# A change to a kernel

A Trainium2 kernel in raw Bass. Each change is traced through the code before it is run; then its result is given, and at the end why.

## The inputs

The reference program's inputs, by name, type and shape:

~~~text
L0_attn_a_x: float32 [4, 512, 256]
L0_attn_a_qkv_w: float32 [16, 48]
L0_attn_a_conv_w0: float32 [8, 1, 3, 3]
L0_attn_a_conv_b0: float32 [8]
L0_attn_a_conv_w1: float32 [8, 1, 3, 3]
L0_attn_a_conv_b1: float32 [8]
L0_attn_a_proj_w: float32 [16, 16]
L0_attn_a_proj_b: float32 [16]
L0_attn_a_ln_w: float32 [16]
L0_attn_a_ln_b: float32 [16]
L0_attn_b_w_qkv: float32 [768, 256]
L0_attn_b_b_qkv: float32 [768]
L0_ffn_gate_W_packed: int32 [2048, 128]
L0_ffn_gate_scales: float32 [2048, 8]
L0_ffn_up_W_packed: int32 [2048, 128]
L0_ffn_up_scales: float32 [2048, 8]
L0_ffn_down_W_packed: int32 [256, 1024]
L0_ffn_down_scales: float32 [256, 64]
~~~

## The kernel

This version passes the check below. Parts that the changes do not touch are left out, as marked.

~~~python
from contextlib import ExitStack
import numpy as np
import concourse.bass as bass
from concourse import mybir
P = 128
B, ROWS, D = 4, 512, 256
RT = ROWS // P
KT = D // P
CH = 16
HCH = CH // 2
WIN = 8
HALVES = D // (WIN * CH)
WG = RT * HALVES
BLK = WIN * HCH
F = 2048
NCH = F // P
QB = 32
NH, HD = 16, 16
HG = P // HD
OW = 64
OUT = 2 * (HD + 1)
PR = 3
EPS = 1e-5
NEG = -1e30
X_EXP = 11
W_EXP = 12
I_EXP = -8
WB_EXP = 6
MAX_EXP = 8
C_ID, C_MQK, C_MKQ, C_COS, C_SIN = 0, 128, 256, 384, 896
C_BOTH = 1408
C_ALL = C_BOTH + OUT
QK_STRIP = {3: (0, 512), 2: (512, 384), 0: (896, 128), 1: (1024, 256)}
KQ_STRIP = {0: (0, 512), 1: (512, 384), 3: (896, 128), 2: (1024, 256)}
STRIPS = 1280
TAKEN = (1, 3, 3, 4)
MATRICES = ("gate", "up", "down")
SIGNALS = """
# ... lines 39 to 57 left out
def program(nc, x, a_qkv_blocks, a_shifted_blocks, a_proj_blocks, a_taps, a_conv_bias, a_proj_w, a_rows,
# ... lines 59 to 61 left out
    ALU = mybir.AluOpType
    ACT = mybir.ActivationFunctionType
    AX = mybir.AxisListType
    ctx = ExitStack()
    with ctx:
        def sb(name, shape, dt=f32):
            return ctx.enter_context(nc.sbuf_tensor(name, shape, dt))
        s = {}
        for name in SIGNALS:
            s[name] = ctx.enter_context(nc.semaphore(name))
# ... lines 72 to 106 left out
        X, xn = (row_memory[:, n * RT * D:(n + 1) * RT * D].rearrange("p (j d) -> p j d", j=RT) for n in range(2))
# ... lines 108 to 114 left out
        arena = sb("arena", [P, 16384])
# ... lines 116 to 130 left out
        banks = ctx.enter_context(nc.psum_tensor("banks", [P, 8, 512], f32))
        def bank(i, n=1):
            return banks[:, i:i + n, :].rearrange("p a b -> p (a b)")
        def chain(eng, sem):
            count = [0]
            def link(ins):
                count[0] += 1
                ins.then_inc(sem, 1)
                eng.wait_ge(sem, count[0])
            return link
        def ln_gather(dve, link):
            for j in range(RT):
                ins = nc.vector.bn_aggr(mv[:, j, :], stats[:, j, :])
            link(ins)
            nc.vector.tensor_scalar(veps[:], mv[:, :, 1], EPS, 2.0 ** (-2 * X_EXP), ALU.add, ALU.mult
                                    ).then_inc(s["var_ready"], 1)
        def ln_root(pool):
            pool.wait_ge(s["var_ready"], 1)
            nc.gpsimd.tensor_tensor(rstd[:], veps[:], half_neg[:, 0:RT], ALU.pow).then_inc(s["rstd_ready"], 1)
        def ln_apply(dve, src):
            dve.wait_ge(s["rstd_ready"], 1)
            for j in range(RT):
                nc.vector.tensor_scalar(xn[:, j, :], src[:, j, :], mv[:, j, 0:1], rstd[:, j:j + 1],
                                        ALU.subtract, ALU.mult).then_inc(s["xn_ready"], 1)
        def keep_clock(o, count):
            for _ in range(count):
                nc.tensor.matmul(o, w_hi[0][:, 0:P], w_hi[0][:, 0:ROWS], start=True, stop=True)
        def transpose_rows(pe, columns, wait_products):
            keep_clock(bank(0), wait_products)
            for j in range(RT):
                pe.wait_ge(s["xn_ready"], j + 1)
                for kt in range(KT):
                    ins = nc.tensor.transpose(bank(6 + kt)[:, j * P:(j + 1) * P], columns(xn[:, j, :], kt), ident)
            ins.then_inc(s["xt_ready"], 1)
            keep_clock(bank(0), 3)
# ... lines 166 to 179 left out
        R = 3
# ... lines 181 to 188 left out
        LAG = 2
# ... lines 190 to 199 left out
        def window_view(t, br, which=None):
            v = t[:, :, which, :] if which is not None else t.rearrange("p a b c -> p a (b c)")
            v = v.rearrange("p a (b c) -> p a b c", c=HCH)
            return v if br == 0 else v.rearrange("p a b c -> p b a c")
        A_STEPS = 16
# ... lines 205 to 220 left out
        def a_qk_products(pool, br, gs):
            q, k = (window_view(qkv[br], br, w) for w in range(2))
            for g in gs:
                if br:
                    pool.wait_ge(s["a_qk_summed"], g // 2 + 1)
                nc.gpsimd.tensor_tensor(
                    prod[:, g, :].rearrange("p (i j c) -> p i j c", i=WIN, j=WIN),
                    q[:, g].unsqueeze(2).broadcast_to([P, WIN, WIN, HCH]),
                    k[:, g].unsqueeze(1).broadcast_to([P, WIN, WIN, HCH]), ALU.mult
                ).then_inc(s["a_qk_ready"], 1)
        def a_av_products(eng, br, gs, ready):
            v = window_view(qkv[br], br, 2)
            for g in gs:
                if br:
                    eng.wait_ge(s["a_av_summed"], g // 2 + 1)
                (nc.gpsimd if ready == "a_av_ready" else nc.vector).tensor_tensor(
                    prod[:, g, :].rearrange("p (i c j) -> p i c j", i=WIN, j=WIN),
                    score[br][:, g].unsqueeze(2).broadcast_to([P, WIN, HCH, WIN]),
                    v[:, g].rearrange("p j c -> p c j").unsqueeze(1).broadcast_to([P, WIN, HCH, WIN]),
                    ALU.mult).then_inc(s[ready], 1)
# ... lines 241 to 365 left out
        def a_qk_sums(dve, link, br, n):
            dve.wait_ge(s["a_qk_ready"], WG * br + 2 * n + 2)
            nc.vector.tensor_reduce(score[br][:, 2 * n:2 * n + 2].rearrange("p g i j -> p (g i j)"),
                                    prod[:, 2 * n:2 * n + 2].rearrange("p g (s c) -> p (g s) c", c=HCH),
                                    AX.X, ALU.add).then_inc(s["a_qk_summed"], 1)
        def a_score_shift(dve, link, br):
            dve.wait_ge(s["a_qk_summed"], 4 * (br + 1))
            s64 = score[br][:].rearrange("p g i j -> p (g i) j")
            link(nc.vector.tensor_reduce(smx[:], s64, AX.X, ALU.max))
            nc.vector.tensor_tensor(s64, s64, smx[:].unsqueeze(2).broadcast_to([P, WG * WIN, WIN]),
                                    ALU.subtract).then_inc(s["a_score_shifted"], 1)
        def a_prob_sums(dve, link, br):
            dve.wait_ge(s["a_exp2_ready" if br else "a_exp_ready"], 1)
            r = rsum[br][:].rearrange("p g i -> p (g i)")
            link(nc.vector.tensor_reduce(r, score[br][:].rearrange("p g i j -> p (g i) j"), AX.X, ALU.add))
            link(nc.vector.reciprocal(r, r))
        def a_av_sums(dve, link, br, n):
            o = window_view(xbr[br], br)
            dve.wait_ge(s["a_av_ready"], 6 * br + (2, 3, 5, 6)[n])
            if n % 2:
                dve.wait_ge(s["a_av_own_ready"], 2 * br + n // 2 + 1)
            for g in (2 * n, 2 * n + 1):
                ins = nc.vector.tensor_reduce(
                    o[:, g], prod[:, g, :].rearrange("p (i c j) -> p i c j", c=HCH, j=WIN), AX.X, ALU.add)
            ins.then_inc(s["a_av_summed"], 1)
        def a_branch_end(dve, link, br):
            o = window_view(xbr[br], br)
            dve.wait_ge(s["a_av_summed"], 4 * (br + 1))
            link(nc.vector.tensor_tensor(o, o, rsum[br][:].unsqueeze(3).broadcast_to([P, WG, WIN, HCH]), ALU.mult))
            nc.vector.tensor_tensor(o, o, window_view(qkv[br], br, 3), ALU.add).then_inc(s["a_branch_ready"], 1)
        def a_vector(dve, link, stage, i):
            full = [P, RT * CH, CH]
            a3 = att.rearrange("p (t c) -> p t c", c=CH)
            if stage == 0:
                if i == 0:
# ... lines 401 to 406 left out
                    link(ins)
                    nc.vector.tensor_scalar(a_veps[:], a_mv[:, :, 1], EPS, None, ALU.add
                                            ).then_inc(s["a_var_ready"], 1)
                if i == 2:
                    dve.wait_ge(s["a_rstd_ready"], 1)
                    for j in range(RT):
                        ins = nc.vector.tensor_scalar(xna[:, j, :], xa[:, j, :], a_mv[:, j, 0:1],
                                                      a_rstd[:, j:j + 1], ALU.subtract, ALU.mult)
                    ins.then_inc(s["a_xn_ready"], 1)
                if 7 <= i < 11:
# ... lines 417 to 423 left out
                if i == 15:
                    a_score_shift(dve, link, 1)
            else:
                if i == 0:
                    a_av_products(dve, 0, (3, 7), "a_av_own_ready")
# ... lines 429 to 441 left out
                if i == 11:
                    for m in range(2):
                        dve.wait_ge(s["a_proj_ready"], 2)
                        ins = nc.vector.tensor_tensor(
                            a3[:, 32 * m:32 * m + 32], bank(6 + m).rearrange("p (t c) -> p t c", c=CH),
                            pb_.unsqueeze(1).broadcast_to([P, 32, CH]), ALU.add)
                    ins.then_inc(s["a_centered"], 1)
                if i == 12:
                    dve.wait_ge(s["a_sq_ready"], 1)
                    link(nc.vector.tensor_reduce(v16[:], att2.rearrange("p (t c) -> p t c", c=CH), AX.X, ALU.add))
                    link(nc.vector.tensor_scalar(v16[:], v16[:], 1.0 / CH, EPS, ALU.mult, ALU.add))
                    link(nc.vector.tensor_scalar(r16[:].bitcast(i32), v16[:].bitcast(i32), 1, None,
                                                 ALU.logical_shift_right))
                    link(nc.vector.tensor_scalar(r16[:].bitcast(i32), r16[:].bitcast(i32), -1.0, float(0x5F3759DF),
                                                 ALU.mult, ALU.add))
                for _ in range({12: 1, 13: 2}.get(i, 0)):
                    link(nc.vector.scalar_tensor_tensor(t16[:], r16[:], -0.5, r16[:], ALU.mult, ALU.mult))
                    link(nc.vector.tensor_tensor(t16[:], t16[:], v16[:], ALU.mult))
                    link(nc.vector.scalar_tensor_tensor(r16[:], t16[:], 1.5, r16[:], ALU.add, ALU.mult))
                if i == 13:
                    link(nc.vector.tensor_tensor(a3, a3, r16[:].unsqueeze(2).broadcast_to(full), ALU.mult))
                if i == 14:
                    link(nc.vector.tensor_tensor(a3, a3, lw.unsqueeze(1).broadcast_to(full), ALU.mult))
                if i == 14:
                    for j in range(RT):
                        nc.vector.tensor_tensor(
                            tok.rearrange("p (j c w) -> p j w c", j=RT, c=CH)[:, j],
                            att.rearrange("p (j w c) -> p j w c", j=RT, c=CH)[:, j],
                            xna[:, j, :].rearrange("p (w c) -> p w c", c=CH), ALU.add
                        ).then_inc(s["a_tok_ready"], 1)
        arena_at[0] = 0
# ... lines 473 to 479 left out
        CODES_AT = {(0, 0): 0, (0, 3): 1, (0, 10): 2}
        BITS_AT = {(0, 1): 0, (0, 4): 1, (0, 12): 2}
        VALUES_AT = {(0, 2): 0, (0, 8): 1, (1, 3): 2}
        SCALE_AT = {(0, 0): 0, (0, 3): 1, (0, 8): 2}
        HIGH_AT = {(0, 2): 0, (0, 8): 1, (1, 3): 2}
        LOW_AT = {(0, 3): 0, (0, 13): 1, (1, 5): 2}
        def weights_vector(dve, link, at):
# ... lines 487 to 496 left out
            if at in VALUES_AT:
# ... lines 498 to 503 left out
                for nib in range(2):
                    if m < 2:
# ... lines 506 to 508 left out
                        for e in range(2):
                            ins = nc.vector.tensor_tensor(o[:, :, e], v[:, :, e], g[:, :, e], ALU.mult)
                    else:
                        o = wf.rearrange("p (c e h) -> p c e h", e=2, h=D)[:, :, nib]
                        v = val.rearrange("p (c h e) -> p e c h", e=2, h=D)[:, nib]
# ... lines 514 to 516 left out
        def prepare(b):
            with nc.Block() as block:
                @block.sync
                def _(sp):
                    def load_matrix(m):
                        w, sc = ((gate_words, gate_scale_t), (up_words, up_scale_t), (down_words, down_scale_t))[m]
                        words_in, scale_in = s[MATRICES[m] + "_words_in"], s[MATRICES[m] + "_scale_in"]
                        if m < 2:
                            sp.dma_start(words[m % 2], w).then_inc(words_in, 16)
                            sp.dma_start(scale[m % 2], sc.unsqueeze(1).broadcast_to([D // QB, QB // 2, F])
                                         ).then_inc(scale_in, 16)
                        else:
                            for c in range(F // D):
                                sp.dma_start(scale[m % 2][:, c * D:(c + 1) * D],
                                             sc[8 * c:8 * c + 8].unsqueeze(1).broadcast_to([8, QB // 2, D])
                                             ).then_inc(scale_in, 16)
                            sp.dma_start(words[m % 2].rearrange("p (c h) -> p c h", h=D),
                                         w.rearrange("(c p) h -> p c h", p=P)).then_inc(words_in, 16)
                    def attn_a(dst, src):
                        sp.dma_start(dst, src).then_inc(s["attn_a_weights_in"], 16)
                    def attn_b(dst, src):
                        sp.dma_start(dst, src).then_inc(s["attn_b_weights_in"], 16)
# ... lines 539 to 550 left out
                    attn_a(conv[:].rearrange("p a b c -> p (a b c)"),
                           a_taps.unsqueeze(0).broadcast_to([P, 2 * 3 * HCH]))
                    attn_a(conv_bias[:], a_conv_bias)
                    attn_a(proj[:], a_proj_w)
                    attn_a(a_row[:].rearrange("p a b -> p (a b)"), a_rows.unsqueeze(0).broadcast_to([P, 3 * CH]))
                    load_matrix(1)
                    attn_b(bqk[:].rearrange("p a b c -> p (a b c)"), b_bias_t)
                    attn_b(bv[:].rearrange("p a b -> p (a b)"), bv_row.unsqueeze(0).broadcast_to([P, NH * HD]))
                    sp.wait_ge(s["weight_f32_ready"], 1)
                    load_matrix(2)
# ... lines 561 to 568 left out
                def _(pool):
# ... lines 570 to 574 left out
                    def between(at):
                        if at in LOW_AT:
                            m = LOW_AT[at]
                            pool.wait_ge(s["weight_hi_ready"], m + 1)
                            nc.gpsimd.tensor_tensor(w_lo[m][:], wf, w_hi[m][:], ALU.subtract
                                                    ).then_inc(s["weight_lo_ready"], 1)
                    pool.wait_ge(s["scale_max_ready"], 1)
# ... lines 582 to 588 left out
                    for i in range(A_STEPS):
                        a_gpsimd(pool, 1, i)
                        between((1, i))
                        if i == 7:
                            pool.wait_ge(s["wb_hi_ready"], 1)
                            nc.gpsimd.tensor_tensor(wb_parts[1], wb32, wb_parts[0], ALU.subtract
                                                    ).then_inc(s["wb_lo_ready"], 1)
                @block.scalar
                def _(act):
                    def between(at):
                        if at in SCALE_AT:
                            m = SCALE_AT[at]
                            act.wait_ge(s["scale_factor_ready"], 1)
                            act.wait_ge(s[MATRICES[m] + "_scale_in"], 16 if m < 2 else 16 * (F // D))
                            nc.scalar.activation(scale[m % 2], scale[m % 2], ACT.Copy, scale=rpow2[:, m:m + 1]
                                                 ).then_inc(s["scale_scaled"], 1)
                        if at in HIGH_AT:
                            m = HIGH_AT[at]
                            act.wait_ge(s["weight_f32_ready"], m + 1)
                            nc.scalar.activation(w_hi[m][:], wf, ACT.Copy).then_inc(s["weight_hi_ready"], 1)
# ... lines 609 to 622 left out
                def _(pe):
                    pe.wait_ge(s["conv_bias_ready"], 1)
                    pe.wait_ge(s["attn_a_weights_in"], 16 * 8)
                    nc.tensor.matmul(bank(0)[:, 0:CH], conv_bias_wide[:], proj[:], start=True, stop=True
                                     ).then_inc(s["conv_bias_projected"], 1)
                    pe.wait_ge(s["consts_in"], 16)
                    pe.wait_ge(s["blocks_ready"], 1)
                    for i in range(A_STEPS):
                        a_tensor(pe, 0, i)
                    pe.wait_ge(s["a_qkv_out"], WG)
                    for i in range(A_STEPS):
                        a_tensor(pe, 1, i)
                @block.vector
                def _(dve):
# ... lines 637 to 643 left out
                    link(nc.vector.tensor_scalar(pow2[:].bitcast(i32), gmax[:].bitcast(i32), 0x7F800000, None,
                                                 ALU.bitwise_and))
                    link(nc.vector.reciprocal(rpow2[:], pow2[:]))
                    nc.vector.tensor_scalar(rpow2[:], rpow2[:], 2.0 ** (W_EXP + 14), None, ALU.mult
                                            ).then_inc(s["scale_factor_ready"], 1)
                    weights_vector(dve, link, (0, 0))
                    dve.wait_ge(s["attn_a_weights_in"], 16 * 8)
                    for tap in range(3):
                        taps = [conv[:, br, tap, :].unsqueeze(1).broadcast_to([P, WIN, HCH]) for br in range(2)]
                        nc.vector.tensor_tensor(bd2[:, 3 + tap], bd2[:, 2], taps[1], ALU.mult)
                        ins = nc.vector.tensor_tensor(shifted[:, tap], shifted[:, tap], taps[0], ALU.mult)
                    link(ins)
                    nc.vector.tensor_copy(conv_bias_wide[:], conv_bias[:].broadcast_to([CH, P])
                                          ).then_inc(s["conv_bias_ready"], 1)
                    link(nc.vector.tensor_tensor(bd1[:, 3], shifted[:, 0], shifted[:, 1], ALU.add))
                    nc.vector.tensor_tensor(bd1[:, 3], bd1[:, 3], shifted[:, 2], ALU.add
                                            ).then_inc(s["blocks_ready"], 1)
                    for i in range(1, A_STEPS):
                        a_vector(dve, link, 0, i)
                        weights_vector(dve, link, (0, i))
                    dve.wait_ge(s["conv_bias_projected"], 1)
                    link(nc.vector.tensor_tensor(pb_, pb_, bank(0)[:, 0:CH], ALU.add))
                    for rows, w, mean in ((bdp[:], WIN, centre[:]),
                                          (pb_.unsqueeze(1), 1, centre[:, 0:1])):
                        n = rows.shape[0]
                        link(nc.vector.tensor_reduce(mean, rows, AX.X, ALU.add))
                        link(nc.vector.tensor_scalar(mean, mean, -1.0 / CH, None, ALU.mult))
                        link(nc.vector.tensor_tensor(rows, rows, mean.unsqueeze(2).broadcast_to([n, w, CH]), ALU.add))
                    dve.wait_ge(s["consts_in"], 16)
                    nc.vector.tensor_copy(masks[:, 0, :], ident)
# ... lines 674 to 688 left out
        def feed_forward(b, stage, next_b):
            last = stage == 1
            side = next_b is not None
            with nc.Block() as block:
                @block.sync
                def _(sp):
                    if side:
                        a_sync(sp, stage, next_b, True)
                    if last:
                        sp.wait_ge(s["f_done"], RT)
                        sp.dma_start(out[bass.ds(b, 1)].rearrange("o (j p) w -> p (o j) w", p=P), xn
                                     ).then_inc(s["x_out_stored"], 16)
                        if not side:
                            sp.wait_ge(s["x_out_stored"], 16)
                @block.gpsimd
                def _(pool):
                    ln_root(pool)
                    for i in range(NCH):
                        pool.wait_ge(s["inter_hi_ready"], i + 1)
                        if i >= R:
                            pool.wait_ge(s["down_used"], i - R + 1)
                        nc.gpsimd.tensor_tensor(il[i % R], inter[i % R], ih[i % R], ALU.subtract
                                                ).then_inc(s["inter_lo_ready"], 1)
                        if side:
                            a_gpsimd(pool, stage, i)
# ... lines 714 to 718 left out
                    def square(i):
                        act.wait_ge(s["gate_ready"], i + 1)
                        if i >= 2:
                            act.wait_ge(s["cubic_ready"], i - 1)
                        nc.scalar.activation(sq[i % 2], bank(i % 2), ACT.Square, scale=c_sq[:, 0:1]
                                             ).then_inc(s["square_ready"], 1)
# ... lines 725 to 743 left out
                def _(pe):
                    transpose_rows(pe, lambda r, kt: r.rearrange("p (m k) -> p k m", k=KT)[:, kt],
                                   12 if stage == 0 else 6)
                    def hidden(m, i, o):
                        n = 0
                        for w, xx, ready in ((w_hi[m], xh, "xt_evacuated"), (w_lo[m], xh, None),
                                             (w_hi[m], xl, "xt_lo_ready")):
                            for kt in range(KT):
                                if i == m == 0 and ready:
                                    pe.wait_ge(s[ready], kt + 1)
                                c = kt * F + i * P
                                ins = nc.tensor.matmul(o, w[:, c:c + P], xx[:, kt, :],
                                                       start=n == 0, stop=n == 3 * KT - 1)
                                n += 1
                        return ins
                    def down(i):
                        c = i * D
                        pe.wait_ge(s["inter_hi_ready"], i + 1)
                        for n, (w, v) in enumerate(((w_hi[2], ih), (w_lo[2], ih), (w_hi[2], il))):
                            if n == 2:
                                pe.wait_ge(s["inter_lo_ready"], i + 1)
                            for ht in range(KT):
                                ins = nc.tensor.matmul(bank(4 + ht), w[:, c + ht * P:c + (ht + 1) * P], v[i % R],
                                                       start=i == 0 and n == 0, stop=i == NCH - 1 and n == 2)
                        ins.then_inc(s["down_used"], 1)
                    for i in range(NCH + LAG):
# ... lines 770 to 774 left out
                        if i >= LAG:
                            down(i - LAG)
                        if side and i < A_STEPS:
                            a_tensor(pe, stage, i)
                    pe.wait_ge(s["down_out"], 1)
# ... lines 780 to 786 left out
                def _(dve):
                    link = chain(dve, s["dve_chain"])
                    if stage == 0:
                        dve.wait_ge(s["a_back"], 16)
                        for j in range(RT):
                            nc.vector.tensor_tensor(X[:, j], xa[:, j], a_back[:, j], ALU.add
                                                    ).then_inc(s["x_taken"], 1)
                        for j in range(RT):
# ... lines 795 to 801 left out
                    for kt in range(KT):
                        dve.wait_ge(s["xt_evacuated"], kt + 1)
                        nc.vector.tensor_tensor(xl[:, kt, :], bank(6 + kt), xh[:, kt, :], ALU.subtract
                                                ).then_inc(s["xt_lo_ready"], 1)
                    def cubic(i):
                        dve.wait_ge(s["square_ready"], i + 1)
                        if i >= 2:
                            dve.wait_ge(s["tanh_ready"], i - 1)
                        nc.vector.scalar_tensor_tensor(cub[i % 2], sq[i % 2], 1.0, bank(i % 2), ALU.add, ALU.mult
                                                       ).then_inc(s["cubic_ready"], 1)
                    cubic(0)
                    for i in range(NCH):
                        dve.wait_ge(s["tanh_ready"], i + 1)
                        link(nc.vector.scalar_tensor_tensor(gl[i % 2], th[i % 2], 1.0, bank(i % 2),
                                                            ALU.add, ALU.mult))
                        dve.wait_ge(s["up_ready"], i + 1)
                        if i >= R:
                            dve.wait_ge(s["inter_lo_ready"], i - R + 1)
                        nc.vector.scalar_tensor_tensor(inter[i % R], gl[i % 2],
                                                       0.5 * 2.0 ** (I_EXP - 2 * (X_EXP + W_EXP)),
                                                       bank(2 + i % 2), ALU.mult, ALU.mult
                                                       ).then_inc(s["inter_ready"], 1)
                        if i + 1 < NCH:
                            cubic(i + 1)
                        if side:
                            a_vector(dve, link, stage, i)
                    dve.wait_ge(s["down_used"], NCH)
                    nc.vector.tensor_scalar(yt[:, 1, :], bank(5), c_dn[:, 0:1], None, ALU.mult
                                            ).then_inc(s["down_out_v"], 1)
                    for j in range(RT):
                        dve.wait_ge(s["down_t_ready"], j + 1)
                        nc.vector.tensor_tensor((xn if last else X)[:, j], X[:, j], bank(j)[:, 0:D], ALU.add
                                                ).then_inc(s["f_done"], 1)
                        if stage == 0 and j:
                            dve.wait_ge(s["f_done"], j)
                            nc.vector.bn_stats(stats[:, j - 1, :], X[:, j - 1, :])
                    if stage == 0:
                        dve.wait_ge(s["f_done"], RT)
                        link(nc.vector.bn_stats(stats[:, RT - 1, :], X[:, RT - 1, :]))
            nc.all_engine_barrier(sems_to_clear=all_signals if stage == 0 or not side else stage_signals)
        arena_at[0] = 0
        qs = part([66, NH, ROWS], f16)
        ks = part([66, NH, ROWS], f16)
        heads_at = arena_at[0]
        qf = part([P, 4, ROWS])
        rsin = part([P, 4, ROWS])
        rh = part([P, 4, ROWS], f16)
        rl = part([P, 4, ROWS], f16)
        vf = part([P, RT, NH, HD])
        arena_at[0] = heads_at
        pt = [part([P, STRIPS]) for _ in range(PR)]
        ph = [part([P, STRIPS], f16) for _ in range(PR)]
        pl = [part([P, STRIPS], f16) for _ in range(PR)]
        ot = [row_memory[:, 2 * RT * D + n * ROWS:2 * RT * D + (n + 1) * ROWS] for n in range(2)]
        nmax = sb("nmax", [P, NH * RT])
        mxh = sb("mxh", [2 * RT, 2, 2, P], f16)
        rec = sb("rec", [P, RT, 2])
        osc = sb("osc", [P, RT, 2, HD])
        ring = 3
        steps = NH + 4
        LEAD = 4
        def act_strips(n):
            return 896 if n < NH - LEAD else 896
        def pool_strips(n):
            return 1152 if n < NH - LEAD else 896
        def max_bank(q):
            return bank(6 + q) if q < 2 else bank(2)[:, 256:]
        def score_base(n):
            return ring * (n % 2) if n < LEAD else 0
        def attention_b():
            with nc.Block() as block:
                @block.sync
                def _(sp):
                    sp.dma_start(ks[64:66], ring_rows).then_inc(s["b_max_row_in"], 16)
                    def spill_out(t):
                        g, which = divmod(t, 2)
                        for lo, src, ready in ((0, rh, "b_hi_ready"), (1, rl, "b_lo_ready")):
                            sp.wait_ge(s[ready], t + 1)
                            sp.dma_start(spill[which, HG * g:HG * g + HG, lo], src[:, t, :]
                                         ).then_inc(s[f"b_spilled{t}"], 16)
                    def stack(t):
                        g, which = divmod(t, 2)
                        heads = slice(HG * g, HG * g + HG)
                        sp.wait_ge(s[f"b_spilled{t}"], 32)
                        stacked = s[f"b_stacked{g}"]
                        both = spill[which, heads].rearrange("n l c r -> (l c) n r")
                        dst = (qs, ks)[which]
                        sp.dma_start(dst[0:2 * HD, heads, :], both).then_inc(stacked, 16)
                        if which:
                            sp.dma_start(dst[2 * HD:4 * HD, heads, :], both).then_inc(stacked, 16)
                        else:
                            for c, lo in ((2, 1), (3, 0)):
                                sp.dma_start(dst[HD * c:HD * c + HD, heads, :],
                                             spill[which, heads, lo].rearrange("n c r -> c n r")
                                             ).then_inc(stacked, 16)
                    spill_out(0)
                    spill_out(1)
                    stack(0)
                    stack(1)
                    spill_out(2)
                    spill_out(3)
                    stack(2)
                    stack(3)
                    for q in range(NH // 2):
                        max_in = s[f"b_max_in{q % 2}"]
                        if q >= 2:
                            sp.wait_ge(max_in, 32 * (q // 2))
                        for lo in range(2):
                            sp.wait_ge(s["b_max_lo"] if lo else s["b_max_hi"], q + 1)
                            sp.dma_start(qs[64 + lo:65 + lo, 2 * q:2 * q + 2, :].rearrange(
                                "o n (t r) -> o (n t) r", r=P), mxh[:, q % 2, lo, :]).then_inc(max_in, 16)
                @block.gpsimd
                def _(pool):
                    ln_root(pool)
                    for t in range(4):
                        pool.wait_ge(s["b_hi_ready"], t + 1)
                        nc.gpsimd.tensor_tensor(rl[:, t, :], qf[:, t, :], rh[:, t, :], ALU.subtract
                                                ).then_inc(s["b_lo_ready"], 1)
                    pool.wait_ge(s["b_vhi_ready"], 1)
                    nc.gpsimd.tensor_tensor(va[:, :, :, HD:2 * HD], vf, va[:, :, :, 0:HD], ALU.subtract
                                            ).then_inc(s["b_vlo_ready"], 1)
                    for n in range(NH):
                        pool.wait_ge(s["b_phi_ready"], n + 1)
                        if n >= PR:
                            pool.wait_ge(s["b_av_done"], n - PR + 1)
                        pool.wait_ge(s["b_phi_end_ready"], n + 1)
                        nc.gpsimd.tensor_tensor(pl[n % PR][:, 0:pool_strips(n)], pt[n % PR][:, 0:pool_strips(n)],
                                                ph[n % PR][:, 0:pool_strips(n)], ALU.subtract
                                                ).then_inc(s["b_plo_ready"], 1)
                @block.scalar
                def _(act):
# ... lines 933 to 940 left out
                    def max_hi(q):
                        act.wait_ge(s["b_max_t_ready"], q + 1)
                        if q >= 2:
                            act.wait_ge(s[f"b_max_in{q % 2}"], 32 * (q // 2))
                        nc.scalar.copy(mxh[:, q % 2, 0, :], max_bank(q)[0:2 * RT, 0:P]
                                       ).then_inc(s["b_max_hi"], 1)
                    max_hi(0)
                    max_hi(1)
                    for n in range(steps):
                        if n % 2 == 0 and 2 <= n and n // 2 + 1 < NH // 2:
                            max_hi(n // 2 + 1)
                        if n < NH:
                            act.wait_ge(s["b_kq_ready"], n + 1)
                            if n >= PR:
                                act.wait_ge(s["b_plo_ready"], n - PR + 1)
                                act.wait_ge(s["b_plo_end_ready"], n - PR + 1)
                            elif n == 0:
                                act.wait_ge(s["b_vlo_ready"], 1)
                                act.wait_ge(s["b_spilled3"], 32)
                            nc.scalar.activation(pt[n % PR], bank(3, 3)[:, 0:STRIPS], ACT.Exp,
                                                 scale=float(HD) ** -0.5).then_inc(s["b_exp_ready"], 1)
                            act.wait_ge(s["b_exp_ready"], n + 1)
                            if n >= PR:
                                act.wait_ge(s["b_av_done"], n - PR + 1)
                            nc.scalar.copy(ph[n % PR][:, 0:act_strips(n)], pt[n % PR][:, 0:act_strips(n)]
                                           ).then_inc(s["b_phi_ready"], 1)
                        if n % 2 == 0 and n >= 4:
                            p = (n - 4) // 2
                            act.wait_ge(s["b_av_done"], 2 * p + 2)
                            if p >= 2:
                                act.wait_ge(s["b_o_t_ready"], p - 1)
                            if p < NH // 2:
                                nc.scalar.copy(ot[p % 2], bank(6 + p % 2)).then_inc(s["b_o_out"], 1)
                @block.tensor
                def _(pe):
                    transpose_rows(pe, lambda r, kt: r[:, kt * P:(kt + 1) * P], 6)
                    def three(o, left, right, wait=False):
                        n = 0
                        for a, b_, ready in ((0, 0, "xt_evacuated"), (1, 0, None), (0, 1, "xt_lo_ready")):
                            for kt in range(KT):
                                if wait and ready:
                                    pe.wait_ge(s[ready], kt + 1)
                                ins = nc.tensor.matmul(o, left(a, kt), right(b_, kt),
                                                       start=n == 0, stop=n == 3 * KT - 1)
                                n += 1
                        return ins
                    for t in range(4):
                        g, which = divmod(t, 2)
# ... lines 989 to 1004 left out
                    def row_scores(n):
                        if n == HG:
                            pe.wait_ge(s["b_stacked1"], 16 * 5)
                        S = bank(score_base(n), ring)
                        for k, (t, (o, w)) in enumerate(QK_STRIP.items()):
                            if n >= 1 and (n >= LEAD or n % 2 == 0 or n == 3):
                                pe.wait_ge(s["b_max_taken"], RT * (n - 1 if n >= LEAD else n - 2) + TAKEN[k])
                            if o >= 1024 and n >= LEAD + 2:
                                pe.wait_ge(s["b_max_lo"], n // 2)
                            nc.tensor.matmul(S[:, o:o + w], qs[0:64, n, t * P:(t + 1) * P], ks[0:64, n, 0:w],
# ... lines 1015 to 1019 left out
                    def max_turn(q):
                        pe.wait_ge(s["b_max_scaled"], q + 1)
                        if q >= 3:
                            pe.wait_ge(s["b_max_lo"], q)
                        nc.tensor.transpose(max_bank(q)[0:2 * RT, 0:P],
                                            nmax[:, 2 * RT * q:2 * RT * (q + 1)], ident
                                            ).then_inc(s["b_max_t_ready"], 1)
                    def column_scores(n):
                        if n % 2 == 0:
                            pe.wait_ge(s[f"b_max_in{n // 2 % 2}"], 32 * (n // 4 + 1))
                        if n >= 1:
                            pe.wait_ge(s["b_exp_ready"], n)
                        else:
                            pe.wait_ge(s["b_max_taken"], RT * LEAD)
                        S = bank(3, 3)
                        for t, (o, w) in KQ_STRIP.items():
# ... lines 1036 to 1041 left out
                    def values(n):
                        p, r = divmod(n, 2)
                        if r == 0 and p < 2:
                            pe.wait_ge(s["b_max_lo"], p + 1)
                        if r == 0 and p >= 2:
                            pe.wait_ge(s["b_o_added"], p - 1)
                        pe.wait_ge(s["b_plo_ready"], n + 1)
                        pe.wait_ge(s["b_plo_end_ready"], n + 1)
                        for t in range(RT):
                            o, w = KQ_STRIP[t]
                            for x, part_ in enumerate((ph, pl)):
                                ins = nc.tensor.matmul(bank(6 + p % 2)[OW * r:OW * r + OW, t * P:ROWS],
                                                       va[:, t, n, :], part_[n % PR][:, o:o + w],
                                                       start=t == 0 and x == 0, stop=t == RT - 1 and x == 1,
                                                       skip_group_check=True)
                        ins.then_inc(s["b_av_done"], 1)
                    def turn(p):
                        pe.wait_ge(s["b_o_out"], p + 1)
                        for j in range(RT):
                            ins = nc.tensor.matmul(bank(6 + p % 2)[:, j * OUT:(j + 1) * OUT],
                                                   ot[p % 2][:, j * P:(j + 1) * P], both_parts,
                                                   start=True, stop=True)
                        ins.then_inc(s["b_o_t_ready"], 1)
                    row_scores(0)
                    row_scores(1)
# ... lines 1067 to 1072 left out
                    for n in range(steps):
                        if n % 2 == 0 and 2 <= n and n // 2 + 1 < NH // 2:
                            max_turn(n // 2 + 1)
                        if n % 2 and n + LEAD < NH:
                            row_scores(n + LEAD)
                        if n < NH:
                            column_scores(n)
                        if n % 2 == 0 and n + LEAD < NH:
                            row_scores(n + LEAD)
                        if n % 2 and n >= 5:
                            turn((n - 5) // 2)
                        if 0 <= n - 2 < NH:
                            values(n - 2)
                @block.vector
                def _(dve):
                    link = chain(dve, s["dve_chain"])
                    ln_gather(dve, link)
                    ln_apply(dve, X)
                    for kt in range(KT):
                        dve.wait_ge(s["xt_evacuated"], kt + 1)
                        nc.vector.tensor_tensor(xl[:, kt, :], bank(6 + kt), xh[:, kt, :], ALU.subtract
                                                ).then_inc(s["xt_lo_ready"], 1)
                    for t in range(4):
                        g, which = divmod(t, 2)
                        for swap, (dst, table) in enumerate(((qf, cos_t), (rsin, sin_t))):
                            dve.wait_ge(s["b_qk_projected"], 2 * t + swap + 1)
                            nc.vector.scalar_tensor_tensor(dst[:, t, :], bank(2 * (t % 3) + swap),
                                                           bqk[:, which, swap, g:g + 1], table, ALU.add, ALU.mult
                                                           ).then_inc(s["b_rope_sum"], 1)
                        dve.wait_ge(s["b_rope_sum"], 2 * t + 2)
                        nc.vector.tensor_tensor(qf[:, t, :], qf[:, t, :], rsin[:, t, :], ALU.add
                                                ).then_inc(s["b_rope_ready"], 1)
                    dve.wait_ge(s["b_v_ready"], 1)
                    for j in range(RT):
                        ins = nc.vector.scalar_tensor_tensor(
                            vf[:, j],
                            bank(6 + j // 2)[:, (j % 2) * D:(j % 2 + 1) * D].rearrange(
                                "p (n c) -> p n c", c=HD), 2.0 ** -(X_EXP + WB_EXP), bv[:], ALU.mult, ALU.add)
                    ins.then_inc(s["b_v_out"], 1)
                    def maxima(n):
                        for k, (t, (o, w)) in enumerate(QK_STRIP.items()):
                            if k != 2:
                                dve.wait_ge(s["b_qk_ready"], 3 * n + (1, 2, 2, 3)[k])
                            nc.vector.tensor_reduce(nmax[:, RT * n + t:RT * n + t + 1],
                                                    bank(score_base(n), ring)[:, o:o + w], AX.X, ALU.max,
                                                    negate=True).then_inc(s["b_max_taken"], 1)
                        if n % 2:
                            m = nmax[:, RT * (n - 1):RT * (n + 1)]
                            dve.wait_ge(s["b_max_taken"], RT * (n + 1))
                            nc.vector.tensor_scalar(m, m, 2.0 ** -MAX_EXP, None, ALU.mult
                                                    ).then_inc(s["b_max_scaled"], 1)
                    def max_lo(q):
                        dve.wait_ge(s["b_max_hi"], q + 1)
                        if q >= 2:
                            dve.wait_ge(s[f"b_max_in{q % 2}"], 32 * (q // 2))
                        nc.vector.tensor_tensor(mxh[:, q % 2, 1, :], max_bank(q)[0:2 * RT, 0:P],
                                                mxh[:, q % 2, 0, :], ALU.subtract).then_inc(s["b_max_lo"], 1)
                    maxima(0)
                    maxima(1)
                    max_lo(0)
                    maxima(2)
                    maxima(3)
                    max_lo(1)
                    for n in range(steps):
                        if n + LEAD < NH:
                            maxima(n + LEAD)
                        if n < NH:
                            dve.wait_ge(s["b_exp_ready"], n + 1)
                            if n >= PR:
                                dve.wait_ge(s["b_av_done"], n - PR + 1)
                            nc.vector.tensor_copy(ph[n % PR][:, act_strips(n):], pt[n % PR][:, act_strips(n):]
                                                  ).then_inc(s["b_phi_end_ready"], 1)
                            dve.wait_ge(s["b_phi_end_ready"], n + 1)
                            nc.vector.tensor_tensor(pl[n % PR][:, pool_strips(n):], pt[n % PR][:, pool_strips(n):],
                                                    ph[n % PR][:, pool_strips(n):], ALU.subtract
                                                    ).then_inc(s["b_plo_end_ready"], 1)
                        if n % 2 and n >= 5:
                            p = (n - 5) // 2
                            dve.wait_ge(s["b_o_t_ready"], p + 1)
                            T = bank(6 + p % 2)[:, 0:RT * OUT].rearrange("p (j r c) -> p j r c", j=RT, r=2)
                            link(nc.vector.reciprocal(rec[:], T[:, :, :, HD]))
                            link(nc.vector.tensor_tensor(osc[:], T[:, :, :, 0:HD],
                                                         rec[:].unsqueeze(3).broadcast_to([P, RT, 2, HD]),
                                                         ALU.mult))
                            xo = X[:, :, 2 * HD * p:2 * HD * (p + 1)].rearrange("p j (r c) -> p j r c", c=HD)
                            nc.vector.tensor_tensor(xo, xo, osc[:], ALU.add).then_inc(s["b_o_added"], 1)
                            dve.wait_ge(s["b_o_added"], p + 1)
                        if n % 2 and (n + 1) // 2 + 1 < NH // 2:
                            max_lo((n + 1) // 2 + 1)
                    for j in range(RT):
                        ins = nc.vector.bn_stats(stats[:, j, :], X[:, j, :])
                    link(ins)
            nc.all_engine_barrier(sems_to_clear=stage_signals)
        prepare(0)
        with nc.Fori(0, B - 1) as b:
            feed_forward(None, 0, b + 1)
            attention_b()
            feed_forward(b, 1, b + 1)
        feed_forward(None, 0, None)
        attention_b()
        feed_forward(B - 1, 1, None)
def shape_constants():
    c = np.zeros((P, C_ALL), np.float32)
    i = np.arange(P)
    c[i, C_ID + i] = 1
    c[:, C_MQK:C_MQK + P] = np.where(i[None, :] > i[:, None], NEG, 0)
    c[:, C_MKQ:C_MKQ + P] = np.where(i[:, None] > i[None, :], NEG, 0)
    for r in range(2):
        n = np.arange(HD)
        c[OW * r + n, C_BOTH + r * (HD + 1) + n] = 1
        c[OW * r + HD + n, C_BOTH + r * (HD + 1) + n] = 1
        c[OW * r + 2 * HD, C_BOTH + r * (HD + 1) + HD] = 1
    inv = (1.0 / np.float32(10000.0) ** (np.arange(0, HD, 2, dtype=np.float32) / np.float32(HD))).astype(np.float32)
    angle = (np.arange(ROWS, dtype=np.float32)[None, :] * inv[i % (HD // 2)][:, None]).astype(np.float32)
    back = 2.0 ** -(X_EXP + WB_EXP)
    sign = np.where(i % HD < HD // 2, -1.0, 1.0)[:, None]
    c[:, C_COS:C_COS + ROWS] = np.cos(angle.astype(np.float64)).astype(np.float32) * back
    c[:, C_SIN:C_SIN + ROWS] = np.sin(angle.astype(np.float64)).astype(np.float32) * sign * back
    return c
def kernel(**inputs):
    import concourse.bacc as bacc
    from concourse.bass_utils import run_bass_kernel_spmd
    given = {n: np.asarray(v) for n, v in inputs.items()}
    a, f = "L0_attn_a_", "L0_ffn_"
    arrays = {"x": np.ascontiguousarray(given[a + "x"])}
    w, pw = given[a + "qkv_w"], given[a + "proj_w"]
    blocks = np.zeros((WIN, CH, 2, 3, WIN, HCH), w.dtype)
    shifted = np.zeros((WIN, CH, 3, WIN, HCH), w.dtype)
    proj = np.zeros((2, WIN, HCH, WIN, CH), pw.dtype)
    for t in range(WIN):
        blocks[t, :, :, :, t, :] = w.reshape(CH, 3, 2, HCH).transpose(0, 2, 1, 3)
        proj[:, t, :, t, :] = pw.reshape(2, HCH, CH)
# ... lines 1205 to 1228 left out
    aps = [nc.dram_tensor(f"in_{n}", v.shape, mybir.dt.from_np(v.dtype), kind="ExternalInput").ap()
           for n, v in arrays.items()]
    scratch = nc.dram_tensor("scratch", (CH, ROWS * CH), mybir.dt.float32, kind="Internal").ap()
    spill = nc.dram_tensor("spill", (2, NH, 2, HD, ROWS), mybir.dt.float16, kind="Internal").ap()
    out = nc.dram_tensor("out_dram", (B, ROWS, D), mybir.dt.float32, kind="ExternalOutput").ap()
    program(nc, *aps, scratch, spill, out)
    r = run_bass_kernel_spmd(nc, [{f"in_{n}": v for n, v in arrays.items()}], core_ids=[0])
    return r.results[0]["out_dram"]
~~~

## The check

Each version is built for the chip and then run in the instruction-level simulator with its race detector on. The run must end, and the outputs must be finite and agree with the reference within bounds. A version can fail by a data race, a semaphore race, a deadlock, NaN or inf, wrong values, a read of memory that it has not written, or a refusal by the build. The simulator fills memory that was never written with NaN and refuses most reads of bytes that still belong to an earlier tile.

## Change 1, to the kernel above

~~~diff
--- before.py
+++ after.py
@@ -863,7 +863,7 @@
         def act_strips(n):
             return 896 if n < NH - LEAD else 896
         def pool_strips(n):
-            return 1152 if n < NH - LEAD else 896
+            return 1152 if n < NH - LEAD else 768
         def max_bank(q):
             return bank(6 + q) if q < 2 else bank(2)[:, 256:]
         def score_base(n):
~~~

### Trace

1. The diff has one hunk. `pool_strips(n)` returns 768 instead of 896 for `n >= NH - LEAD`, that is for heads n = 12 to 15; heads 0 to 11 keep 1152. The touched buffers are `pl`, `pt` and `ph`, each [P, 1280] in a ring of PR = 3. The touched instructions are the GpSimd subtract over `0:pool_strips(n)` and the VectorE subtract over `pool_strips(n):`. `act_strips(n)` stays 896. No PSUM bank, semaphore name or count changes.

2. Coverage of `pl`: for n = 12, GpSimd writes columns 0:768 and VectorE writes 768:1280, a width of 512. The two slices meet at 768 with neither gap nor overlap, so every column that `values(n)` reads is written. For n = 5, the split is 0:1152 and 1152:1280, as before. Both operands remain SBUF tensors with matching shapes, so they stay legal. Coverage closes.

3. Coverage of `ph`: ScalarE writes `ph[n % PR][:, 0:act_strips(n)]`, columns 0:896, and increments `b_phi_ready`. VectorE writes `ph[n % PR][:, act_strips(n):]`, columns 896:1280, and increments `b_phi_end_ready`. These slices are unchanged.

4. Does the GpSimd subtract at n = 12 have its inputs? It reads `ph` 0:768, all from ScalarE, after `pool.wait_ge(s["b_phi_ready"], n + 1)` = 13. It also waits `b_phi_end_ready` >= 13, unneeded for this head but harmless. The `pt` columns come from the Exp, which ScalarE waited for through `b_exp_ready` before the copy whose increment is `b_phi_ready`. The read is ordered.

5. Does the VectorE subtract at n = 12 have its inputs? It reads `ph[0][:, 768:1280]`. Columns 896:1280 are VectorE's own copy, closed by `dve.wait_ge(s["b_phi_end_ready"], n + 1)` = 13. Columns 768:896 are now ScalarE's, written by `nc.scalar.copy(ph[n % PR][:, 0:act_strips(n)], ...)`, whose completion is `b_phi_ready` = 13. Before the change the slice began at 896 and contained none of these columns.

6. Is there a VectorE wait that reaches `b_phi_ready` = 13? In the trip n = 12, `n + LEAD < NH` is 16 < 16, so `maxima` is not called. The waits are `b_exp_ready` >= 13, `b_av_done` >= 10, and `b_phi_end_ready` >= 13. The Exp increments `b_exp_ready` before ScalarE starts the copy of head 12, so that wait does not cover the copy. `b_av_done` = 10 concerns head 9. `b_phi_end_ready` is raised by VectorE itself.

7. Could an earlier trip order it indirectly? At n = 11 VectorE waits `b_o_t_ready` >= 4, with p = 3. That follows `b_o_out` 4, which ScalarE issues in its trip n = 10, before the head 12 copy. `max_lo` at n = 11 would be 7 < 8, so it runs with q = 7 and waits `b_max_hi` >= 8 and `b_max_in1` >= 96. `max_hi(7)` is issued at ScalarE trip n = 12 (12 // 2 + 1 = 7), ahead of the Exp and the copy of head 12. None of these follows the copy.

8. Timing of the conflict: once `b_exp_ready` reaches 13, ScalarE waits for `b_av_done` 10 and then copies 896 columns, while VectorE, under the same two conditions, copies 384 columns and proceeds to subtract. The Trainium skill says the engines run in parallel and meet only through semaphores, and that unsynced access to the same memory is a hazard. VectorE can read 768:896 while ScalarE is still writing them, or while they still hold head 9's values.

9. Last trip, n = 15: slot 0, VectorE waits `b_exp_ready` 16, `b_av_done` 13, `b_phi_end_ready` 16. Again nothing covers `b_phi_ready` 16. Heads 13 and 14 have the same shape. For n = 0 to 11 VectorE reads only 1152:1280, inside its own copy, so those heads are safe.

10. Reuse of slots: TensorE waits both `b_plo_ready` and `b_plo_end_ready` at n + 1 in `values`. VectorE's wider `pl` write follows `b_av_done` n - 2, so head n - 3 has been read. No count changed, so no deadlock arises.

11. Ranking: the unordered ScalarE write and VectorE read of `ph` columns 768:896, first at n = 12, exists on every schedule. Stale head 9 values would be finite and could also make wrong residuals, but that follows from the same race. The forecast is a data race in `attention_b`.

Verdict before the run: it fails with a data race (chance of passing: 3 in 100).

### Result

The version failed with a data race.

~~~text
RaceCondition: Single-core race (core 0)
READ(arena) without proper synchronization with prior op WRITE(arena) which is Activation instruction #137, but this READ is only synchronized with Activation instructions through #136.
Prior Instruction I-1832 : ACT TensorCopy wait:S[b_av_done]>=10 out=[dt.float16@arena_set+24064:[[32768, 128], [1, 896]]] in=[dt.float32@arena_set+8192:[[16384, 128], [1, 896]]]  update:S[b_phi_ready]++1
Current Instruction I-2849 : DVE TensorTensor wait:S[b_phi_end_ready]>=13 out=[dt.float16@arena_set+28672:[[32768, 128], [1, 512]]] in=[dt.float32@arena_set+8960:[[16384, 128], [1, 512]], dt.float16@arena_set+24832:[[32768, 128], [1, 512]]] op=AluOpType.subtract  update:S[b_plo_end_ready]++1
~~~

## Trying a fix

Steps 5 and 6 found this fault. The message's WRITE at 24064, 896 long, is ScalarE's copy raising `b_phi_ready`; its READ at 24832 is VectorE's subtract, 768 columns in. They share 128 columns. VectorE needs a `b_phi_ready` wait wherever `pool_strips(n)` is below `act_strips(n)`.

~~~diff
--- before.py
+++ after.py
@@ -1144,4 +1144,6 @@
                                                   ).then_inc(s["b_phi_end_ready"], 1)
                             dve.wait_ge(s["b_phi_end_ready"], n + 1)
+                            if pool_strips(n) < act_strips(n):
+                                dve.wait_ge(s["b_phi_ready"], n + 1)
                             nc.vector.tensor_tensor(pl[n % PR][:, pool_strips(n):], pt[n % PR][:, pool_strips(n):],
                                                     ph[n % PR][:, pool_strips(n):], ALU.subtract
~~~

For heads 12 to 15 the wait for `b_phi_ready` at n + 1 puts the subtract after ScalarE's copy of the same head. That copy waits only for `b_exp_ready` and `b_av_done` counts that VectorE has already waited for, so no cycle forms. Increments of `b_phi_ready` come from ScalarE alone, one per head, and GpSimd already waits on them. The `pl` and `pt` reuse waits still cover the moved columns, so a second fault is unlikely. Chance of passing: 95 in 100.

The patched version passed the check.

The run confirms that the wait cures the race on `ph` columns 768:896 with no deadlock; the patched version was not run on a chip. The condition adds the wait for heads 12 to 15 only, and the split at 768 stays. What it gives up is any overlap of VectorE's subtract with ScalarE's copy of the same head. The GpSimd subtract also reads `ph` and already has both waits. TensorE's matmuls in `values` read `ph` too, after both `b_plo_ready` and `b_plo_end_ready`, and `b_plo_ready` rises only after both copies of the head.

## Why change 1 failed

The deciding rule is from the Trainium skill's overview: engines run in parallel, and only semaphores order them. Before the change, VectorE's subtract for heads 12 to 15 started at column 896, where its own copy starts, so `dve.wait_ge(s["b_phi_end_ready"], n + 1)` covered everything it read from `ph`. A chip is exposed too: VectorE can subtract half-written or head 9 data (not run).

The trace in hindsight. Step 9's "last trip" is only the last head, since `steps` is 20 and the loop runs on to n = 19; the verdict does not rest on it. Steps 5 and 6 decided it, and step 7 rightly ruled out the indirect orders. Step 9's slot 0 and `b_av_done` 13 for n = 15 also hold.

The failing run settles that the first reported pair is head 12 in slot 0. It does not show heads 13 to 15, nor the stale finite values of step 11 (not run). The pass of the patched version shows no second fault behind the race, and it bears out step 10: the waits on slot reuse suffice for the moved columns, and no deadlock arises.

To carry over. When a column split between two engines moves, compare it with the split of the instruction that produces the operand: each column that crosses to another engine's writer needs a wait on that writer's completion semaphore, or on a count that is reached only after that write has completed. A wait on the instruction before the writer does not do.
